# A change to a kernel

A Trainium2 kernel in Tile for eight cores. Each change is traced through the code before it is run; then its result is given, and at the end why.

## The inputs

From the reference program:

~~~python
kernel_name = 'mk_rec_standalone_d1_rec_r8_9c35a6'
_drawn_inputs = setup_float32
def setup_float32(seed: int=0):
    np.random.seed(seed)
    _w = jnp.asarray
    def _rec_inputs():
        import jax
        import jax.numpy as jnp
        _rk = jax.random.key(0)
        r_goods = -6.35064e-05 + 0.99983 * jax.random.normal(jax.random.fold_in(_rk, 1), (2048, 200, 32), jnp.float32)
        r_candidate_ad = -0.00499425 + 1.0058 * jax.random.normal(jax.random.fold_in(_rk, 2), (2048, 32), jnp.float32)
        return (r_goods, r_candidate_ad)
    r_goods, r_candidate_ad = _rec_inputs()
    def _L0_rec_setup():
        import jax, jax.numpy as jnp
        import numpy as np
        B, N, K = (1024, 200, 32)
        HID = 36
        IN_DIM = K * (K + 2)
        key = jax.random.key(0)
        ks = jax.random.split(key, 4)
        candidate_ad = jax.random.normal(ks[0], (B, K), dtype=jnp.float32)
        goods = jax.random.normal(ks[1], (B, N, K), dtype=jnp.float32)
        W1 = jax.random.normal(ks[2], (IN_DIM, HID), dtype=jnp.float32) * (1.0 / np.sqrt(IN_DIM))
        b1 = jnp.zeros((HID,), dtype=jnp.float32)
        W2 = jax.random.normal(ks[3], (HID, 1), dtype=jnp.float32) * (1.0 / np.sqrt(HID))
        b2 = jnp.zeros((1,), dtype=jnp.float32)
        return {'candidate_ad': candidate_ad, 'goods': goods, 'W1': W1, 'b1': b1, 'W2': W2, 'b2': b2}
    _L0_rec_all = _L0_rec_setup()
    _L0_rec_in = {k: v for k, v in _L0_rec_all.items() if k in ('W1', 'b1', 'W2', 'b2')}
    del _L0_rec_all
    return {'r_goods': r_goods, 'r_candidate_ad': r_candidate_ad, 'L0_rec_W1': _L0_rec_in['W1'], 'L0_rec_b1': _L0_rec_in['b1'], 'L0_rec_W2': _L0_rec_in['W2'], 'L0_rec_b2': _L0_rec_in['b2']}
def setup_float32(seed=0):
    import zlib
    import numpy as np
    out = dict(_drawn_inputs(seed))
    spreads = {'L0_rec_b1': (0.0, 0.352)}
    factors = {}
    for name, (base, spread) in spreads.items():
        noise = np.random.default_rng([zlib.crc32(name.encode()), seed]).standard_normal(out[name].shape)
        drawn = base * np.exp(spread * noise) if base else spread * noise
        out[name] = jnp.asarray(drawn.astype(out[name].dtype))
    for name, factor in factors.items():
        out[name] = (out[name] * factor).astype(out[name].dtype)
    return out
def setup_inputs():
    return {k: jnp.asarray(v).astype(jnp.bfloat16) for k, v in setup_float32(0).items()}
~~~

## The kernel

This version passes the check below.

~~~python
from concourse import mybir
import concourse.bass as bass
BF = mybir.dt.bfloat16
F32 = mybir.dt.float32
ACTF = mybir.ActivationFunctionType
ALU = mybir.AluOpType
ONES2 = 1.0019378662109375
def input_shard_spec():
    a = ("core_a", "core_b", "hbm")
    return {"r_goods": (a, None, None), "r_candidate_ad": (a, None)}
NT = 22
NG = 8
NA = 4
DG = 2
BATCHES = [(0, 5), (5, 10), (10, 15), (15, 19), (19, 21), (21, 22)]
def kernel(tc, ins, outs):
    nc = tc.nc
    goods = ins["r_goods"]
    ad = ins["r_candidate_ad"]
    W1, b1, W2, b2 = (ins["L0_rec_" + s] for s in ("W1", "b1", "W2", "b2"))
    out = outs[0]
    def dram(ap, off, dims):
        return bass.AP(tensor=ap.tensor, offset=ap.offset + off, ap=dims)
    gf = goods[:, :, :]
    with tc.sbuf_pool(name="sb", bufs=1) as sb, \
            tc.psum_pool(name="ps", bufs=1) as ps, tc.psum_pool(name="pp", bufs=3) as pp:
        L = sb.tile([96, NT, 800], BF, name="L")
        L25 = sb.tile([100, 66, 256], BF, name="L25")
        G = [sb.tile([128, 800], BF, name=f"G{i}") for i in range(NG)]
        BD = sb.tile([128, 88, 128], BF, name="BD")
        Dsb = sb.tile([96, 88, 36], BF, name="Dsb")
        Waug = sb.tile([33, 1152], BF, name="Waug")
        Whj = sb.tile([128, 36, 32], BF, name="Whj")
        Wk = sb.tile([33, 36], BF, name="Wk")
        adl = sb.tile([32, 256], BF, name="adl")
        adT = sb.tile([128, 264], BF, name="adT")
        bsb = sb.tile([22, 4, 128], BF, name="bsb")
        w2c = sb.tile([108, 1], BF, name="w2c")
        W2BD = sb.tile([108, 3], BF, name="W2BD")
        b2b = sb.tile([100, 1], BF, name="b2b")
        b2f = sb.tile([100, 1], F32, name="b2f")
        A = [sb.tile([108, 828], BF, name=f"A{i}") for i in range(NA)]
        mask1 = sb.tile([100, 4], BF, name="mask1")
        SI = sb.tile([128, 4, 32], BF, name="SI")
        w_sb = sb.tile([100, 66, 8], BF, name="w_sb")
        Wm = sb.tile([100, 66, 8, 4], BF, name="Wm")
        Y = sb.tile([128, 4, 264], BF, name="Y")
        R = sb.tile([128, 64], BF, name="R")
        every = sb.tile([128, 8, 64], BF, name="every")
        Z = sb.tile([128, 512], BF, name="Z")
        dum = sb.tile([1, 1], F32, name="dum")
        wps = ps.tile([128, 512], F32, name="wps")
        ops = ps.tile([128, 512], F32, name="ops")
        def load_L(t0, t1):
            if t0 == 0:
                nc.sync.dma_start(out=L[64:96, 0, :], in_=dram(gf, 0, [[800, 32], [1, 800]]))
            else:
                nc.sync.dma_start(out=L[:, t0:t1, :], in_=dram(gf, (12 * t0 - 8) * 6400, [[800, 96], [76800, t1 - t0], [1, 800]]))
        def load_L25(t0, t1):
            c0, c1 = max(3 * t0, 2), 3 * t1
            nc.sync.dma_start(out=L25[:, c0:c1, :], in_=dram(gf, (4 * c0 - 8) * 6400, [[256, 100], [25600, c1 - c0], [1, 256]]))
        w1f = W1[:, :]
        with tc.manual_schedule():
            nc.scalar.dma_start(out=Waug[0:32, :], in_=dram(w1f, 64 * 36, [[1152, 32], [1, 1152]]))
            nc.sync.dma_start(out=adl[:].rearrange("p (a i) -> p a i", a=8), in_=ad.rearrange("(a p) i -> p a i", p=32))
            nc.sync.dma_start(out=Waug[32:33, :], in_=dram(w1f, 32 * 36, [[1152, 1], [1, 1152]]))
            nc.scalar.dma_start(out=Wk[0:32, :], in_=W1[0:32, :])
            nc.sync.dma_start(out=Wk[32:33, :], in_=b1.rearrange("(o h) -> o h", o=1))
            load_L(0, 1)
            load_L(1, 3)
            load_L(3, 6)
            nc.vector.memset(Z[:].bitcast(F32), 0.0)
            nc.gpsimd.memset(dum[:], 0.0)
            nc.gpsimd.memset(adT[32:64, :].bitcast(F32), 0.0)
            nc.gpsimd.memset(adT[64:128, :].bitcast(F32), 0.0)
            nc.gpsimd.memset(adT[0:32, 0:8], 0.0)
            nc.gpsimd.memset(adT[32:33, :].bitcast(F32), ONES2)
            nc.vector.memset(Whj[32:64].bitcast(F32), 0.0)
            nc.vector.memset(Whj[64:128].bitcast(F32), 0.0)
            nc.scalar.activation(dum[:], dum[:], ACTF.Sigmoid)
            nc.gpsimd.memset(BD[:, 0:16, :].bitcast(F32), 0.0)
            nc.gpsimd.memset(G[0][0:64, :].bitcast(F32), 0.0)
            for i in range(NA):
                nc.gpsimd.memset(A[i][:, 800:828], 0.0)
            nc.gpsimd.memset(BD[:, 16:, :].bitcast(F32), 0.0)
            for i in range(4, NG):
                nc.gpsimd.memset(G[i][96:128, :].bitcast(F32), ONES2)
            def dummies(n, w):
                for _ in range(n):
                    nc.tensor.matmul(ops[:, 0:w], Z[:, 0:128], Z[:, 0:w], start=True, stop=True)
            dummies(5, 512)
            nc.vector.transpose(adT[0:32, 8:264], adl[:])
            nc.vector.memset(bsb[:], 0.0)
            wj = Waug[:].rearrange("p (j h) -> p h j", h=36)
            nc.vector.tensor_copy(Whj[0:33, 0:20, :], wj[:, 0:20, :])
            nc.scalar.activation(Whj[0:33, 20:36, :], wj[:, 20:36, :], ACTF.Identity)
            adk = adT[0:33].rearrange("p (t c) -> p c t", c=12)
            for k in range(4):
                for q in range(3):
                    c = 36 * (3 * k + q)
                    nc.tensor.matmul(wps[0:22, c:c + 36], adk[:, 4 * q + k, :], Wk[:], start=True, stop=True)
            nc.vector.tensor_copy(bsb[:, :, 0:108], wps[0:22, 0:432].rearrange("p (k c) -> p k c", k=4))
            for i in range(4):
                nc.vector.memset(G[i][96:128, :].bitcast(F32), ONES2)
            def bias_dma(t0, t1):
                nc.sync.dma_start(out=BD[96:97, 4 * t0:4 * t1, :].rearrange("p (t k) c -> p t k c", k=4), in_=bsb[t0:t1])
            load_L(6, 8)
            bias_dma(0, 4)
            load_L(8, 10)
            bias_dma(4, NT)
            adq = adT[:].rearrange("p (t q k) -> p q t k", q=3, k=4)
            Dv = Dsb[:].rearrange("p g h -> p h g")
            def newP():
                return pp.tile([128, 4, 256], F32, name="P")
            for h0 in range(0, 36, 10):
                m = min(10, 36 - h0)
                P = newP()
                Pf = P[:].rearrange("p (a b) c -> p a (b c)", a=2)
                for a in range(2):
                    mm = min(5, m - 5 * a)
                    if mm <= 0:
                        continue
                    hb = h0 + 5 * a
                    for i in range(mm):
                        for q in range(3):
                            nc.tensor.matmul(Pf[32 * q:32 * q + 32, a, i * 88:i * 88 + 88], Whj[:, hb + i, :], adq[:, q], start=True, stop=True)
                    i_ = Pf[0:96, a, 0:88 * mm].rearrange("p (h g) -> p h g", g=88)
                    if hb in (10, 25):
                        nc.vector.tensor_copy(Dv[:, hb:hb + mm, :], i_)
                    else:
                        nc.scalar.activation(Dv[:, hb:hb + mm, :], i_, ACTF.Identity)
            dummies(6, 256)
            def diag(t0, t1, engs):
                for q in range(3):
                    o = BD[32 * q:32 * q + 32, 4 * t0:4 * t1, 36 * q:36 * q + 36].bitcast(F32)
                    i = Dsb[32 * q:32 * q + 32, 4 * t0:4 * t1, :].bitcast(F32)
                    if engs[q] is nc.scalar:
                        nc.scalar.activation(o, i, ACTF.Copy)
                    else:
                        engs[q].tensor_copy(o, i)
            def tr(T):
                g = G[T % NG]
                if T == 0:
                    nc.vector.transpose(g[64:96, :], L[64:96, 0, :])
                else:
                    nc.vector.transpose(g[0:96, :], L[:, T, :])
            def mm1(T):
                P = newP()
                g = G[T % NG][:].rearrange("p (nn k ng) -> p k ng nn", k=4, ng=8)
                for k in range(4):
                    nc.tensor.matmul(P[:, k, 0:200], BD[:, 4 * T + k, :], g[:, k], start=True, stop=True)
                a = A[T % NA]
                nc.scalar.activation(a[:, 0:800].rearrange("p (nn k n) -> p k nn n", nn=8, k=4),
                                     P[0:108, :, 0:200].rearrange("p k (n nn) -> p k nn n", nn=8), ACTF.Sigmoid)
            def mm2(T, bi):
                t0, _ = BATCHES[bi]
                a = A[T % NA]
                base = (bi % 2) * 256 + (T - t0) * 24
                wv = wps[:, base:base + 24].rearrange("p (q nn) -> p nn q", nn=8)
                for nn in range(8):
                    nc.tensor.matmul(wv[:, nn, :], a[:, nn * 100:nn * 100 + 128], W2BD[:], start=True, stop=True)
            def evac_w(bi, last=False):
                t0, t1 = BATCHES[bi]
                n = 24 * (t1 - t0)
                c0, c1 = 3 * t0, 3 * t1
                base = (bi % 2) * 256
                m = 8 * (c1 - c0)
                wo = Wm[:, c0:c1].rearrange("p c n k -> p (c n) k")
                mk = mask1[:].unsqueeze(1).to_broadcast([100, m, 4])
                if last:
                    nc.vector.scalar_tensor_tensor(out=wo, in0=wps[0:100, base:base + n].unsqueeze(2).to_broadcast([100, m, 4]),
                                                   scalar=b2f[:, 0:1], in1=mk, op0=ALU.add, op1=ALU.mult)
                    return
                nc.scalar.activation(w_sb[:, c0:c1, :], wps[0:100, base:base + n].rearrange("p (c n) -> p c n", n=8), ACTF.Identity, bias=b2f[:, 0:1])
                nc.gpsimd.tensor_tensor(out=wo, in0=w_sb[:, c0:c1, :].rearrange("p c n -> p (c n)").unsqueeze(2).to_broadcast([100, m, 4]),
                                        in1=mk, op=ALU.mult)
            def mm3(bi):
                t0, t1 = BATCHES[bi]
                c0, c1 = 3 * t0, 3 * t1
                base = (bi % 2) * 256
                for c in range(max(c0, 2), c1):
                    o = ops[:, base + 16 * (c - c0):base + 16 * (c - c0) + 16]
                    for hf in range(2):
                        nc.tensor.matmul(o, L25[:, c, 128 * hf:128 * hf + 128],
                                         Wm[:, c, 4 * hf:4 * hf + 4, :].rearrange("p n k -> p (n k)"), start=(hf == 0), stop=(hf == 1))
            def evac_y(bi):
                t0, t1 = BATCHES[bi]
                c0, c1 = 3 * t0, 3 * t1
                base = (bi % 2) * 256
                a0 = max(c0, 2)
                nc.vector.tensor_copy(Y[:, :, 4 * a0:4 * c1].rearrange("p n (c k) -> p c n k", k=4),
                                      ops[:, base + 16 * (a0 - c0):base + 16 * (c1 - c0)].rearrange("p (c n k) -> p c n k", n=4, k=4))
            tr(0)
            tr(1)
            diag(0, DG, [nc.scalar, nc.vector, nc.vector])
            tr(2)
            tr(3)
            diag(DG, 6, [nc.gpsimd] * 3)
            diag(6, 12, [nc.gpsimd] * 3)
            diag(12, NT, [nc.gpsimd] * 3)
            nc.sync.dma_start(out=w2c[:], in_=dram(W2[:, :], 0, [[0, 3], [1, 36], [1, 1]]))
            nc.sync.dma_start(out=b2b[:], in_=dram(b2[:], 0, [[0, 100], [1, 1]]))
            nc.gpsimd.affine_select(out=W2BD[:], in_=w2c[:].to_broadcast([108, 3]), pattern=[[-36, 3]], compare_op=ALU.is_ge, fill=0.0, base=0, channel_multiplier=1)
            nc.gpsimd.affine_select(out=W2BD[:], in_=W2BD[:], pattern=[[36, 3]], compare_op=ALU.is_ge, fill=0.0, base=35, channel_multiplier=-1)
            nc.gpsimd.memset(mask1[:], 1.0)
            nc.gpsimd.affine_select(out=mask1[:], in_=mask1[:], pattern=[[-25, 4]], compare_op=ALU.is_ge, fill=0.0, base=0, channel_multiplier=1)
            nc.gpsimd.affine_select(out=mask1[:], in_=mask1[:], pattern=[[25, 4]], compare_op=ALU.is_ge, fill=0.0, base=24, channel_multiplier=-1)
            nc.gpsimd.tensor_copy(b2f[:], b2b[:])
            nc.gpsimd.memset(SI[:], 0.0)
            nc.gpsimd.affine_select(out=SI[:], in_=SI[:], pattern=[[-32, 4], [-1, 32]], compare_op=ALU.not_equal, fill=1.0, base=0, channel_multiplier=1)
            load_L(10, 14)
            load_L25(0, 5)
            load_L(14, 18)
            load_L25(5, 10)
            load_L(18, 22)
            for b in BATCHES[2:]:
                load_L25(*b)
            batch_of = {t: i for i, b in enumerate(BATCHES) for t in range(*b)}
            end_of = {b[1] - 1: i for i, b in enumerate(BATCHES)}
            pend = []
            ypend = []
            nb = len(BATCHES)
            for s in range(NT + 2):
                if 4 <= s + 4 < NT:
                    tr(s + 4)
                if s < NT:
                    mm1(s)
                T = s - 2
                if pend and pend[0][0] == s:
                    bi = pend.pop(0)[1]
                    mm3(bi)
                    ypend.append((s + 4, bi))
                if ypend and ypend[0][0] == s:
                    evac_y(ypend.pop(0)[1])
                if T >= 0:
                    mm2(T, batch_of[T])
                    if T in end_of:
                        bi = end_of[T]
                        if bi >= nb - 2:
                            for _, y in ypend:
                                evac_y(y)
                            ypend = []
                            for _, y in pend:
                                mm3(y)
                                evac_y(y)
                            pend = []
                        evac_w(bi, last=bi >= nb - 2)
                        if bi >= nb - 2:
                            mm3(bi)
                            evac_y(bi)
                        else:
                            pend.append((s + 3, bi))
            Yv = Y[:, :, 8:264].rearrange("p n (b t) -> p n t b", t=2)
            for hf in range(2):
                for n in range(4):
                    nc.tensor.matmul(wps[:, 256 + 32 * hf:256 + 32 * hf + 32], Yv[:, n, hf, :], SI[:, n, :], start=(n == 0), stop=(n == 3))
            nc.vector.tensor_copy(R[:], wps[:, 256:320])
        with tc.collective(replica_groups=[list(range(8))], shared_outs=[every[:]], sems=1) as cc:
            (recv,) = cc.sems
            cc.remote_dma_broadcast_einops(every[:], R[:], remote_sem=recv, repeat="R p f -> S p R f")
            cc.wait_inc(recv, 16, acquire=[every[:]])
        nc.sync.dma_start(out=out[:, :].flatten().rearrange("(r p f) -> p r f", r=8, p=128), in_=every[:])
~~~

## The check

Each version is built for the chip and then run in the instruction-level simulator with its race detector on. The run must end, and the outputs must be finite and agree with the reference within bounds. A version can fail by a data race, a semaphore race, a deadlock, NaN or inf, wrong values, a read of memory that it has not written, or a refusal by the build. The simulator fills memory that was never written with NaN and refuses most reads of bytes that still belong to an earlier tile. Tile gives a tile its slot at its first write; tiles of one tag take their slots in the order in which the code first writes them, while other ready work may be reordered; a deadlock over slots is found when the kernel is built.

## Change 1, to the kernel above

~~~diff
--- before.py
+++ after.py
@@ -1,3 +1,4 @@
+from contextlib import ExitStack
 from concourse import mybir
 import concourse.bass as bass
 BF = mybir.dt.bfloat16
@@ -23,7 +24,7 @@
         return bass.AP(tensor=ap.tensor, offset=ap.offset + off, ap=dims)
     gf = goods[:, :, :]
     with tc.sbuf_pool(name="sb", bufs=1) as sb, \
-            tc.psum_pool(name="ps", bufs=1) as ps, tc.psum_pool(name="pp", bufs=3) as pp:
+            tc.psum_pool(name="ps", bufs=1) as ps:
         L = sb.tile([96, NT, 800], BF, name="L")
         L25 = sb.tile([100, 66, 256], BF, name="L25")
         G = [sb.tile([128, 800], BF, name=f"G{i}") for i in range(NG)]
@@ -49,8 +50,8 @@
         every = sb.tile([128, 8, 64], BF, name="every")
         Z = sb.tile([128, 512], BF, name="Z")
         dum = sb.tile([1, 1], F32, name="dum")
-        wps = ps.tile([128, 512], F32, name="wps")
-        ops = ps.tile([128, 512], F32, name="ops")
+        wp = [ps.tile([128, 5, 3, 8], F32, name=f"wp{i}") for i in range(2)]
+        op = [ps.tile([128, 256], F32, name=f"op{i}") for i in range(2)]
         def load_L(t0, t1):
             if t0 == 0:
                 nc.sync.dma_start(out=L[64:96, 0, :], in_=dram(gf, 0, [[800, 32], [1, 800]]))
@@ -60,7 +61,7 @@
             c0, c1 = max(3 * t0, 2), 3 * t1
             nc.sync.dma_start(out=L25[:, c0:c1, :], in_=dram(gf, (4 * c0 - 8) * 6400, [[256, 100], [25600, c1 - c0], [1, 256]]))
         w1f = W1[:, :]
-        with tc.manual_schedule():
+        with ExitStack() as es, tc.manual_schedule():
             nc.scalar.dma_start(out=Waug[0:32, :], in_=dram(w1f, 64 * 36, [[1152, 32], [1, 1152]]))
             nc.sync.dma_start(out=adl[:].rearrange("p (a i) -> p a i", a=8), in_=ad.rearrange("(a p) i -> p a i", p=32))
             nc.sync.dma_start(out=Waug[32:33, :], in_=dram(w1f, 32 * 36, [[1152, 1], [1, 1152]]))
@@ -87,49 +88,44 @@
                 nc.gpsimd.memset(G[i][96:128, :].bitcast(F32), ONES2)
             def dummies(n, w):
                 for _ in range(n):
-                    nc.tensor.matmul(ops[:, 0:w], Z[:, 0:128], Z[:, 0:w], start=True, stop=True)
-            dummies(5, 512)
+                    nc.tensor.matmul(op[0][:, 0:w], Z[:, 0:128], Z[:, 0:w], start=True, stop=True)
+            dummies(10, 256)
             nc.vector.transpose(adT[0:32, 8:264], adl[:])
             nc.vector.memset(bsb[:], 0.0)
             wj = Waug[:].rearrange("p (j h) -> p h j", h=36)
             nc.vector.tensor_copy(Whj[0:33, 0:20, :], wj[:, 0:20, :])
             nc.scalar.activation(Whj[0:33, 20:36, :], wj[:, 20:36, :], ACTF.Identity)
             adk = adT[0:33].rearrange("p (t c) -> p c t", c=12)
-            for k in range(4):
-                for q in range(3):
-                    c = 36 * (3 * k + q)
-                    nc.tensor.matmul(wps[0:22, c:c + 36], adk[:, 4 * q + k, :], Wk[:], start=True, stop=True)
-            nc.vector.tensor_copy(bsb[:, :, 0:108], wps[0:22, 0:432].rearrange("p (k c) -> p k c", k=4))
-            for i in range(4):
-                nc.vector.memset(G[i][96:128, :].bitcast(F32), ONES2)
+            adq = adT[:].rearrange("p (t q k) -> p q t k", q=3, k=4)
+            Dv = Dsb[:].rearrange("p g h -> p h g")
             def bias_dma(t0, t1):
                 nc.sync.dma_start(out=BD[96:97, 4 * t0:4 * t1, :].rearrange("p (t k) c -> p t k c", k=4), in_=bsb[t0:t1])
-            load_L(6, 8)
-            bias_dma(0, 4)
-            load_L(8, 10)
-            bias_dma(4, NT)
-            adq = adT[:].rearrange("p (t q k) -> p q t k", q=3, k=4)
-            Dv = Dsb[:].rearrange("p g h -> p h g")
+            with tc.psum_pool(name="dp", bufs=4) as dp:
+                P = dp.tile([128, 512], F32, name="D")
+                for k in range(4):
+                    for q in range(3):
+                        c = 36 * (3 * k + q)
+                        nc.tensor.matmul(P[0:22, c:c + 36], adk[:, 4 * q + k, :], Wk[:], start=True, stop=True)
+                nc.vector.tensor_copy(bsb[:, :, 0:108], P[0:22, 0:432].rearrange("p (k c) -> p k c", k=4))
+                load_L(6, 8)
+                bias_dma(0, 4)
+                load_L(8, 10)
+                bias_dma(4, NT)
+                for hb in range(0, 36, 5):
+                    m = min(5, 36 - hb)
+                    P = dp.tile([128, 512], F32, name="D")
+                    for i in range(m):
+                        for q in range(3):
+                            nc.tensor.matmul(P[32 * q:32 * q + 32, i * 88:i * 88 + 88], Whj[:, hb + i, :], adq[:, q], start=True, stop=True)
+                    i_ = P[0:96, 0:88 * m].rearrange("p (h g) -> p h g", g=88)
+                    if hb in (5, 15, 25):
+                        nc.vector.tensor_copy(Dv[:, hb:hb + m, :], i_)
+                    else:
+                        nc.scalar.activation(Dv[:, hb:hb + m, :], i_, ACTF.Identity)
+                dummies(8, 256)
+            pp = es.enter_context(tc.psum_pool(name="pp", bufs=2))
             def newP():
                 return pp.tile([128, 4, 256], F32, name="P")
-            for h0 in range(0, 36, 10):
-                m = min(10, 36 - h0)
-                P = newP()
-                Pf = P[:].rearrange("p (a b) c -> p a (b c)", a=2)
-                for a in range(2):
-                    mm = min(5, m - 5 * a)
-                    if mm <= 0:
-                        continue
-                    hb = h0 + 5 * a
-                    for i in range(mm):
-                        for q in range(3):
-                            nc.tensor.matmul(Pf[32 * q:32 * q + 32, a, i * 88:i * 88 + 88], Whj[:, hb + i, :], adq[:, q], start=True, stop=True)
-                    i_ = Pf[0:96, a, 0:88 * mm].rearrange("p (h g) -> p h g", g=88)
-                    if hb in (10, 25):
-                        nc.vector.tensor_copy(Dv[:, hb:hb + mm, :], i_)
-                    else:
-                        nc.scalar.activation(Dv[:, hb:hb + mm, :], i_, ACTF.Identity)
-            dummies(6, 256)
             def diag(t0, t1, engs):
                 for q in range(3):
                     o = BD[32 * q:32 * q + 32, 4 * t0:4 * t1, 36 * q:36 * q + 36].bitcast(F32)
@@ -155,41 +151,37 @@
             def mm2(T, bi):
                 t0, _ = BATCHES[bi]
                 a = A[T % NA]
-                base = (bi % 2) * 256 + (T - t0) * 24
-                wv = wps[:, base:base + 24].rearrange("p (q nn) -> p nn q", nn=8)
+                wv = wp[bi % 2][:, T - t0]
                 for nn in range(8):
-                    nc.tensor.matmul(wv[:, nn, :], a[:, nn * 100:nn * 100 + 128], W2BD[:], start=True, stop=True)
+                    nc.tensor.matmul(wv[:, :, nn], a[:, nn * 100:nn * 100 + 128], W2BD[:], start=True, stop=True)
             def evac_w(bi, last=False):
                 t0, t1 = BATCHES[bi]
-                n = 24 * (t1 - t0)
                 c0, c1 = 3 * t0, 3 * t1
-                base = (bi % 2) * 256
+                wv = wp[bi % 2][0:100, 0:t1 - t0].rearrange("p t q n -> p (t q n)")
                 m = 8 * (c1 - c0)
                 wo = Wm[:, c0:c1].rearrange("p c n k -> p (c n) k")
                 mk = mask1[:].unsqueeze(1).to_broadcast([100, m, 4])
                 if last:
-                    nc.vector.scalar_tensor_tensor(out=wo, in0=wps[0:100, base:base + n].unsqueeze(2).to_broadcast([100, m, 4]),
+                    nc.vector.scalar_tensor_tensor(out=wo, in0=wv.unsqueeze(2).to_broadcast([100, m, 4]),
                                                    scalar=b2f[:, 0:1], in1=mk, op0=ALU.add, op1=ALU.mult)
                     return
-                nc.scalar.activation(w_sb[:, c0:c1, :], wps[0:100, base:base + n].rearrange("p (c n) -> p c n", n=8), ACTF.Identity, bias=b2f[:, 0:1])
+                nc.scalar.activation(w_sb[:, c0:c1, :], wv.rearrange("p (c n) -> p c n", n=8), ACTF.Identity, bias=b2f[:, 0:1])
                 nc.gpsimd.tensor_tensor(out=wo, in0=w_sb[:, c0:c1, :].rearrange("p c n -> p (c n)").unsqueeze(2).to_broadcast([100, m, 4]),
                                         in1=mk, op=ALU.mult)
             def mm3(bi):
                 t0, t1 = BATCHES[bi]
                 c0, c1 = 3 * t0, 3 * t1
-                base = (bi % 2) * 256
                 for c in range(max(c0, 2), c1):
-                    o = ops[:, base + 16 * (c - c0):base + 16 * (c - c0) + 16]
+                    o = op[bi % 2][:, 16 * (c - c0):16 * (c - c0) + 16]
                     for hf in range(2):
                         nc.tensor.matmul(o, L25[:, c, 128 * hf:128 * hf + 128],
                                          Wm[:, c, 4 * hf:4 * hf + 4, :].rearrange("p n k -> p (n k)"), start=(hf == 0), stop=(hf == 1))
             def evac_y(bi):
                 t0, t1 = BATCHES[bi]
                 c0, c1 = 3 * t0, 3 * t1
-                base = (bi % 2) * 256
                 a0 = max(c0, 2)
                 nc.vector.tensor_copy(Y[:, :, 4 * a0:4 * c1].rearrange("p n (c k) -> p c n k", k=4),
-                                      ops[:, base + 16 * (a0 - c0):base + 16 * (c1 - c0)].rearrange("p (c n k) -> p c n k", n=4, k=4))
+                                      op[bi % 2][:, 16 * (a0 - c0):16 * (c1 - c0)].rearrange("p (c n k) -> p c n k", n=4, k=4))
             tr(0)
             tr(1)
             diag(0, DG, [nc.scalar, nc.vector, nc.vector])
@@ -251,10 +243,11 @@
                         else:
                             pend.append((s + 3, bi))
             Yv = Y[:, :, 8:264].rearrange("p n (b t) -> p n t b", t=2)
+            Rp = newP()[:, 0, 0:64]
             for hf in range(2):
                 for n in range(4):
-                    nc.tensor.matmul(wps[:, 256 + 32 * hf:256 + 32 * hf + 32], Yv[:, n, hf, :], SI[:, n, :], start=(n == 0), stop=(n == 3))
-            nc.vector.tensor_copy(R[:], wps[:, 256:320])
+                    nc.tensor.matmul(Rp[:, 32 * hf:32 * hf + 32], Yv[:, n, hf, :], SI[:, n, :], start=(n == 0), stop=(n == 3))
+            nc.vector.tensor_copy(R[:], Rp)
         with tc.collective(replica_groups=[list(range(8))], shared_outs=[every[:]], sems=1) as cc:
             (recv,) = cc.sems
             cc.remote_dma_broadcast_einops(every[:], R[:], remote_sem=recv, repeat="R p f -> S p R f")
~~~

### Trace

1. The diff, hunk by hunk.
   - An `ExitStack` import is added, and `pp` is dropped from the outer `with`.
   - `wps` and `ops` (one bank each) become `wp[0..1]` of [128, 5, 3, 8] F32 and `op[0..1]` of [128, 256] F32.
   - The `with` gains `ExitStack() as es`.
   - Dummies write `op[0]`, first as 10 of width 256.
   - The bias matmuls and the D loop move into a pool `dp`, `bufs=4`, tag `D`. Evacuation by the Vector engine moves from hb 10, 25 to hb 5, 15, 25. The loop memsetting `G[i][96:128]` for `range(4)` leaves. `adq` and `Dv` move up.
   - `pp` reopens with `bufs=2`, and the old D loop goes.
   - `mm2`, `evac_w`, `mm3` and `evac_y` index `wp[bi % 2]` and `op[bi % 2]`.
   - `Rp` comes from `newP()` instead of `wps`.

2. Do the banks fit? A `wp` tile is 5·3·8·4 = 480 bytes, and an `op` tile is 1024 bytes. Each pads to one 2 KiB bank, so four banks are held. `dp` takes 4 × 2048 bytes, the other four. After `dp` closes, `pp` takes 2 × 4096 bytes, again four banks. The peak is 8 of 8, which fits.

3. Can the `D` slots deadlock? The tiles are one for the bias and one each for hb = 0, 5, ..., 35, nine in all over four slots. Each is written by the Tensor engine, read once by Vector or Scalar, then never used again. The fifth tile (hb = 15) needs one of the first four released, such as the bias tile; its reader, `tensor_copy(bsb...)`, was issued earlier and needs only the bias matmuls. At hb = 35, m = 1, columns 0:88 are used; at m = 5 the columns reach 440 of 512. No later instruction holds a slot, so there is no cycle.

4. Are the moved names ready? `adT` is written by memsets and the transpose, `Wk` and `Waug` by DMAs, and `Whj` by memsets and copies, all before the matmuls in the code. `bsb` is memset before the copy into columns 0:108, and the two bias DMAs follow that copy. `Z` is memset before the dummies. These reads have writers.

5. Is `mm2` indexing the same bytes? The old view was 24 columns as (q nn), indexed at nn. The new `wp[bi % 2][:, T - t0]` is [128, 3, 8], and `wv[:, :, nn]` picks 3 columns with step 8. T = 0: batch 0, row 0. T = 12: batch 2, t0 = 10, row 2 of `wp[0]`. T = 21: batch 5, row 0 of `wp[1]`. The maximum row is 4. `a[:, 700:828]` at nn = 7 ends inside 828, and columns 800:828 are memset. Each column is written once with `start=True`; by the Trainium skill's PSUM page, the start clears bits and not data, so earlier columns stay.

6. Does `evac_w` read written columns? It takes `wp[bi % 2][0:100, 0:t1 - t0]`: 120 columns at batch 0, 48 at batch 4 (t 19 to 21), 24 at batch 5. All were written by `mm2`, and the flattened order is t, q, n, as before.

7. Does `mm3` stay inside `op`? For batch 0, c runs 2..14, and the columns reach 16·15 = 240 of 256. For batch 5, c runs 63..65, columns 0:48. Reuse of `op[0]` by batch 2 comes after `evac_y(0)`: batch 0 ends at T = 4, s = 6, its `mm3` is at s = 9 and `evac_y` at s = 13; batch 2's `mm3` comes at s = 19. The groups sharing a bank run start then stop in sequence.

8. `Rp` is [128, 64] in one bank of a `pp` tile. It is written by eight matmuls, with `start` on n = 0 for each 32-column half, and read whole by `tensor_copy`. The halves are disjoint and sequential. This is legal for the Tensor and Vector engines.

9. The removed block: who writes `G[0..3][96:128]` now? The old lines were `for i in range(4): nc.vector.memset(G[i][96:128, :].bitcast(F32), ONES2)`. The remaining memset of those partitions is under `for i in range(4, NG):`, which covers i = 4..7 only. That `for` line is not touched by a hunk. No added line writes any `G`.

10. Other writers of G[0..3]: `nc.gpsimd.memset(G[0][0:64, :]...)` covers partitions 0:64 of G[0]. `tr(0)` writes `g[64:96, :]`; `tr(1)`, `tr(2)`, `tr(3)` write `g[0:96, :]`. In the loop, `tr(8)` writes G[0][0:96] and likewise later. Partitions 96:128 of G[0], G[1], G[2] and G[3] have no writer on any path.

11. Are they read? `mm1(0)` at s = 0 builds `g = G[0][:].rearrange("p (nn k ng) -> p k ng nn", k=4, ng=8)` over all 128 partitions, and the matmul contracts `BD[:, 4 * T + k, :]` with `g[:, k]`. So partitions 96..127 stream in with columns of every k. `BD` row 96 holds the bias, which needs the ones row; rows 97..127 are zero, but the fill for unwritten bytes is NaN, and zero times NaN is still NaN. The contraction would put NaN into every `P[:, k, 0:200]`, then through the sigmoid into `A[0]`.

12. Could some slot hold old finite data? `sb` has `bufs=1`, and each `G{i}` has its own name, so no earlier tile wrote those bytes. The same read occurs at T = 0, 1, 2, 3, 8..11, 16..19. At T = 4 the tile is G[4], whose rows 96:128 are memset, so half of the tiles stay good.

13. Weighing: the bank split, slot reuse and new indices hold. The fault certain on every schedule is the read by `mm1(0)` of `G[0][96:128]`, which lost its only writer. It comes before any output. The forecast is a read of never-written memory, which may show itself as NaN in the first product.

Verdict before the run: it reads memory that it has not written, or goes out of bounds (chance of passing: 3 in 100).

### Result

The version read memory that it had not written, or went out of bounds.

~~~text
concourse.bass_interp.WorkerFailure: Worker process crashed during simulation: 1 (exit code 1), 2 (exit code 1), 3 (exit code 1), 4 (exit code 1), 5 (exit code 1), 6 (exit code 1), 7 (exit code 1), 8 (exit code 1)
Worker 1 raised RuntimeError: Attempt to read data for sbuf tensor G0_102 (id: 8) accessed memory that's partially uninitialized
(The other workers' errors are in this exception's `raised`, and on stderr.)
~~~

## Trying a fix

Steps 9 to 11 found this fault. The message names `G0_102`, the tile `G[0]`, as partially uninitialized: its rows 96:128 lost their only writer when the `range(4)` memset was removed, and `mm1(0)` reads all 128 partitions. The same rows of `G[1]` to `G[3]` need the memset back.

~~~diff
--- before.py
+++ after.py
@@ -108,4 +108,6 @@
                         nc.tensor.matmul(P[0:22, c:c + 36], adk[:, 4 * q + k, :], Wk[:], start=True, stop=True)
                 nc.vector.tensor_copy(bsb[:, :, 0:108], P[0:22, 0:432].rearrange("p (k c) -> p k c", k=4))
+                for i in range(4):
+                    nc.vector.memset(G[i][96:128, :].bitcast(F32), ONES2)
                 load_L(6, 8)
                 bias_dma(0, 4)
~~~

The four memsets return to their old place after the `bsb` copy, so rows 96:128 of `G[0]` to `G[3]` hold finite ones before `mm1(0)` to `mm1(3)`, and `tr` never overwrites them. No memory is added. The remaining risk is in the parts of the change that the crash hid: the `dp` to `pp` bank handover, with `op` and `wp` filling the other four banks, and the new `wp` views. The trace's counts for these hold. Chance of passing: 90 in 100.

The patched version passed the check.

The run confirms that the four restored memsets cure the fault, though not on a chip. It also bears out the forecast that the pool handover and the new `wp` and `op` views hold together, none of them tested alone. The patch takes back one removed loop and keeps the bank split. It adds no ordering beyond these writes.

## Why change 1 failed

The rule that decides the case is the check's own: a matmul such as `mm1`'s may not read memory that was never written, even where a factor is zero. Before the change, the removed loop protected these rows.

A chip would be harmed too: row 96 of `BD` carries the bias, with `b1` in it, and multiplies row 96 of G. Without the ones, the bias is scaled by leftover SBUF bytes for T = 0 to 3, 8 to 11 and 16 to 19.

The trace in hindsight. The forecast before the first run was right, by the right cause. Step 9 decided it, by setting the deleted `range(4)` loop against the surviving `range(4, NG)`; step 10 ruled out other writers and step 11 found the reader.

The slot numbers of step 7 hold on a recount: batch 0 is evacuated at s = 13, and batch 2 ends at T = 14, s = 16, so its `mm3` comes at s = 19. Step 3 is not complete where it says that `tensor_copy(bsb...)` needs only the bias matmuls: it also follows `nc.vector.memset(bsb[:], 0.0)`, which stands earlier on the same engine and holds no `D` slot, so the conclusion stays.

The message settles that the read is refused before any NaN appears, which step 13 left half open. The patched version keeps the bank split that steps 2 to 8 cleared, and its pass agrees with them.

To carry over. When a change rewrites a block of setup code, list every initialising write that the deleted lines contained and find, for each buffer index and partition range, who still writes it before any instruction reads it.
